# A change to a kernel

A Trainium2 kernel in raw Bass. Each change is traced through the code before it is run; then its result is given, and at the end why.

## The inputs

From the reference program:

~~~python
kernel_name = 'mk_gnn_resnorm_d2_gnn_r8_8beab9'
~~~

The reference program's inputs, by name, type and shape:

~~~text
x: float32 [6250, 128]
src: int32 [100000]
dst: int32 [100000]
edge_attr_16: float32 [100000, 16]
L0_gnn_W1: float32 [272, 128]
L0_gnn_b1: float32 [128]
L0_gnn_W2: float32 [128, 128]
L0_gnn_b2: float32 [128]
L0_gnn_W3: float32 [256, 128]
L0_gnn_b3: float32 [128]
L0_gnn_W4: float32 [128, 128]
L0_gnn_b4: float32 [128]
L1_gnn_eps: float32 []
L1_gnn_W1: float32 [128, 128]
L1_gnn_b1: float32 [128]
L1_gnn_W2: float32 [128, 128]
L1_gnn_b2: float32 [128]
L1_gnn_gamma: float32 [128]
L1_gnn_beta: float32 [128]
~~~

## The kernel

This version passes the check below. Parts that the changes do not touch are left out, as marked.

~~~python
from contextlib import ExitStack
import concourse.bass as bass
from concourse import mybir
ACT = mybir.ActivationFunctionType
ALU = mybir.AluOpType
AX_X = mybir.AxisListType.X
AX_XY = mybir.AxisListType.XY
F32 = mybir.dt.float32
I32 = mybir.dt.int32
ds = bass.ds
P = 128
D = 128
FE = 16
CH = 4
GE = CH * P
W = 64
# ... lines 17 to 22 left out
STEPS = 4
ROWS = 96
# ... lines 25 to 30 left out
PAD_DST = -1000.0
LN_EPS = 1e-5
def done(n):
    return n + 1 + START
def landed(n):
    return 16 * (n + 1) + START
def build(nc, x, src, dst, ef, W1, b1, W2, b2, W3, b3, W4, b4, eps, V1, c1, V2, c2, gamma, beta, out):
    N, E = x.shape[0], src.shape[0]
    NG = -(-E // GE)
    NPAIR = NG // 2
# ... lines 41 to 48 left out
    LAST_E = E - (NG - 1) * GE
    LAST_P = LAST_E // CH
    assert LAST_E % CH == 0
    GT = NG - P
# ... lines 53 to 55 left out
    NCH = ROWS * CH
# ... lines 57 to 64 left out
    with ExitStack() as ctx:
        def sb(name, shape, dt=F32):
            return ctx.enter_context(nc.sbuf_tensor(name, shape, dt))
        def sem(name):
            return ctx.enter_context(nc.semaphore(name))
        counters = {}
        def counter(name, engine):
            counters.setdefault(engine, []).append(sem(name))
            return counters[engine][-1]
        ident = sb("ident", [P, P])
# ... lines 75 to 84 left out
        w2 = sb("w2", [P, D])
        w2t = sb("w2t", [P, D])
        w3 = sb("w3", [P, 2, D])
        w23 = sb("w23", [P, D])
        cdeg = sb("cdeg", [P, D])
        w4 = sb("w4", [P, D])
# ... lines 91 to 97 left out
        b2_col = sb("b2_col", [P, 1])
# ... lines 99 to 104 left out
        dst_rows_f = sb("dst_rows_f", [P, 2, GE])
# ... lines 106 to 116 left out
        misfit_count = sb("misfit_count", [1, 1], I32)
        block_min = sb("block_min", [P, NBLK])
        block_of_row = sb("block_of_row", [ROWS, NBLK])
        row_min = sb("row_min", [ROWS, 1])
        sign = sb("sign", [ROWS, 3])
        block_base = sb("block_base", [1, NBLK], I32)
        chunk_min = sb("chunk_min", [P, 3])
        chunk_base = sb("chunk_base_col", [P, 3], I32)
# ... lines 125 to 131 stand in the diff
        S = sb("S", [P, NPAD])
        T = sb("T", [P, NPAD])
        xs = sb("xs", [P, 2, BT, D])
        xTs = sb("xTs", [P, 2, BN])
        As = sb("As", [P, 2, BT, D])
# ... lines 137 to 143 stand in the diff
        ef_s = sb("ef_s", [P, 2, 2 * CH * FE])
        oh = sb("oh", [P, 2, 2 * CH, PW])
# ... lines 146 to 150 left out
        hid = sb("hid", [P, 2 * P])
# ... lines 152 to 159 left out
        bank = [ctx.enter_context(nc.psum_tensor(f"bank{i}", [P, 512], F32)) for i in range(8)]
        turned_ps = bank[5][:, 2 * P:4 * P]
        iota_ps = bank[7][:, 0:PW]
# ... lines 163 to 170 stand in the diff
        rows_kept = S[:, 2 * OCT * DW:2 * OCT * DW + 2 * CH * D].rearrange("p (h n) -> p h n", h=2)
        src_hot = xT[:, 0:4 * OCT * P].rearrange("p (u t n) -> p u t n", u=2, t=2)
# ... lines 173 to 180 left out
        wef_in = sem("wef_in")
        w_in = sem("w_in")
# ... lines 183 to 189 stand in the diff
        iota_kept = sem("iota_kept")
        zeroed = sem("zeroed")
# ... lines 192 to 197 left out
        dst_turned = sem("dst_turned")
        dst_ready = sem("dst_ready")
        lo_made = sem("lo_made")
# ... lines 201 to 224 left out
        w2_turned = sem("w2_turned")
        w2_ready = sem("w2_ready")
        w23_ps = sem("w23_ps")
        w23_ready = sem("w23_ready")
        x_turned = counter("x_turned", "pe")
        xTs_made = counter("xTs_made", "act")
# ... lines 231 to 236 stand in the diff
        ef_turned = counter("ef_turned", "pe")
        efT_made = counter("efT_made", "act")
# ... lines 239 to 284 left out
        v_made = counter("v_made", "dve")
# ... lines 286 to 300 left out
        r_made = counter("r_made", "dve")
# ... lines 302 to 317 left out
        def of_pair(lag, body):
            return lag, NPAIR, body
        def of_unit(lag, body):
            def at_even(i, m, q):
                if m % 2 == 0:
                    body(i // 2 if isinstance(i, int) else q * 2 + m // 2)
            return lag, 2 * UNITS, at_even
# ... lines 325 to 328 left out
        def tile_of(n, m, q):
            if isinstance(n, int) and n >= UNITS - 4:
# ... lines 331 to 334 left out
        def skewed(items, stages):
            reach = max(stage[0] for stage in stages)
            for s in range(items + reach):
# ... lines 338 to 343 stand in the diff
                for lag, count, body in stages:
                    if 0 <= s - lag < count:
                        body(s - lag, (s - lag) % STEPS, (s - lag) // STEPS)
            def whole(t):
                first, last = t * STEPS, t * STEPS + STEPS - 1
                return last < limit and not any(first <= s <= last for s in special) and \
                    all(lag <= first and last - lag < count for lag, count, _ in stages)
            t = 0
            while t * STEPS < total:
# ... lines 353 to 358 stand in the diff
                            for lag, count, body in stages:
                                m = (p - lag) % STEPS
                                body(q * STEPS + (p - lag), m, q + (p - lag - m) // STEPS)
                    t = end
                else:
                    for s in range(t * STEPS, min(t * STEPS + STEPS, total)):
                        plain(s)
                    t += 1
# ... lines 367 to 369 left out
            skewed(NB + 1, [(lag, sized(body)) for lag, body in stages])
        def only_at(parts):
# ... lines 372 to 377 stand in the diff
            return not (isinstance(t, int) and t == 0)
        def tiles(j):
            return 2 if isinstance(j, int) and j == UNITS - 1 else 1
        def moved(n, j):
            return landed(n + (tiles(j) - 1))
        def last_pair(j):
            return min(2 * j + 3, NPAIR - 1) if isinstance(j, int) else 2 * j + 3
        def rsqrt_on_pool(j):
            return isinstance(j, int) and j >= FIRST_ON_POOL
# ... lines 387 to 434 left out
        SORTED = 62
        TURNS = (30, 31, 34, 35, 41, 42, 45, 46, 52, 53, 58, 59)
        SLOT_BLOCKS = [NB // 2 + 1, NB // 2]
        def row(a):
            return a.rearrange("(a n) -> a n", a=1)
# ... lines 440 to 443 left out
        def _(sp):
            start_counters(sp, "sp")
            def load_rows(rows, of, s):
                sp.dma_start(rows[:, 0, :], of[0:P * GE].rearrange("(g e) -> g e", e=GE)).then_inc(s, 16)
                sp.dma_start(rows[0:GT - 1, 1, :],
                             of[P * GE:(NG - 1) * GE].rearrange("(g e) -> g e", e=GE)).then_inc(s, 16)
                sp.dma_start(rows[GT - 1:GT, 1, 0:LAST_E], row(of[(NG - 1) * GE:E])).then_inc(s, 16)
                sp.dma_start(rows[GT - 1:GT, 1, LAST_E:GE], row(of[E - (GE - LAST_E):E])).then_inc(s, 16)
            def load_block(b, u, t, nt):
                sp.wait_ge(x_turned, done(b - 2))
                if nt == BT:
                    sp.dma_start(xs[:, u, :, :], x[0:NB * BN, :].rearrange("(n t p) d -> p n t d", t=BT, p=P)
                                 [:, ds(b, 1), :, :].rearrange("p a t d -> p (a t) d")).then_inc(x_in[u], 16)
                else:
                    sp.dma_start(xs[0:LAST_ROWS, u, 0, :], x[NB * BN:N, :]).then_inc(x_in[u], 16)
            def store_A(b, u, t, nt):
                sp.wait_ge(A_made, done(b))
                if nt == BT:
                    sp.dma_start(A_d[0:NB * BN, :].rearrange("(n t p) d -> p n t d", t=BT, p=P)
                                 [:, ds(b, 1), :, :].rearrange("p a t d -> p (a t) d"),
                                 As[:, u, :, :]).then_inc(A_out[u], 16)
                else:
# ... lines 466 to 484 stand in the diff
                    e0 = 2 * k * GE
                    sp.dma_start(to[:, 0, :], ef[e0:e0 + GE, :].rearrange("(p j) f -> p (j f)", j=CH)) \
                        .then_inc(ef_in[u], 16)
                    sp.dma_start(to[0:LAST_P, 1, :],
                                 ef[e0 + GE:E, :].rearrange("(p j) f -> p (j f)", j=CH)).then_inc(ef_in[u], 16)
                    sp.dma_start(to[LAST_P:P, 1, :],
                                 ef[0:GE - LAST_E, :].rearrange("(p j) f -> p (j f)", j=CH)) \
# ... lines 492 to 495 left out
            def load_weights():
                for to, of in ((w2[:, :], W2), (w3[:, :, :], W3.rearrange("(h k) n -> k h n", h=2)),
# ... lines 498 to 504 left out
                    sp.dma_start(to, of).then_inc(w_in, 16)
            def load_unit0(j, run=0):
                sp.wait_ge(xb_made, done(of_run(j, run) - 1))
                for tile, t, rows in tile_rows(j):
                    sp.dma_start(xt[0:rows, t, :], x[ds(tile * P, rows), :]).then_inc(xt_in, 16)
            def load_unit1(n, j, parity):
                sp.wait_ge(y_made, done(n - (1 if parity is None or tiles(j) > 1 else 2)))
                for tile, t, _ in tile_rows(j):
                    sp.dma_start(xt[:, place(t, parity, j), :], x1_d[tile_cols(tile), :]).then_inc(x1_in[parity or 0], 16)
            def store_chunks():
                sp.wait_ge(chunks_ready, 1)
                sp.dma_start(rel_d.rearrange("(q p) e -> p q e", p=P),
                             src_chunks.rearrange("p (q e) -> p q e", q=3)).then_inc(chunks_out, 16)
# ... lines 518 to 522 left out
            def load_octet(o, m, q):
# ... lines 524 to 526 left out
                sp.dma_start(src_bc[:, u, :], rel_d[ds(o * OCT, OCT), :].rearrange("c e -> (c e)").unsqueeze(0)
                             .to_broadcast([P, OCT * P])).then_inc(src_bc_in[u], 16)
# ... lines 529 to 541 left out
            def any_order():
                sp.dma_start(ef_s[:, 0, CH * FE:], ef[0:P * CH, :].rearrange("(p j) f -> p (j f)", j=CH)) \
                    .then_inc(ef_in[0], 16)
                with sp.Fori(0, NG - 1) as i:
                    load_any(i)
                load_any(NG - 1, LAST_P)
                all_units0(sp, load_unit0)
                sp.wait_ge(x1_out, landed(2 * NT - 1))
# ... lines 550 to 555 stand in the diff
            either_order(sp, ordered1, any_order)
        @block.gpsimd
        def _(pool):
            start_counters(pool, "pool")
            g = nc.gpsimd
            g.memset(ident[:, :], 0.0).then_inc(id_zero, 1)
# ... lines 562 to 570 left out
                g.iota(even_odd[:, t:t + 1], [[0, 1]], base=t, channel_multiplier=2,
                       allow_small_or_imprecise_dtypes=True)
# ... lines 573 to 583 stand in the diff
                for h in range(2):
                    shape = [P, CH, D]
                    g.tensor_tensor(terms_r[:, u, h, :, :], wef[:, :].unsqueeze(1).to_broadcast(shape),
                                    own_rows[:, h * CH:(h + 1) * CH].unsqueeze(2).to_broadcast(shape),
# ... lines 588 to 648 left out
        def _(act):
# ... lines 650 to 653 left out
            act.dma_start(wef[:, :], W1[2 * D:2 * D + FE, :].unsqueeze(0)
                          .to_broadcast([P // FE, FE, D])).then_inc(wef_in, 16)
            act.dma_start(b1_bc[:, :], row(b1).to_broadcast([P, D])).then_inc(wab_in, 16)
            def keep_xT(b, u, t, nt):
# ... lines 658 to 660 left out
                a.copy(xTs[:, u, 0:nt * P], bank[u][:, 0:nt * P]).then_inc(xTs_made, 1)
            blocks((0, keep_xT))
# ... lines 663 to 671 stand in the diff
                last.then_inc(xw_made, 1)
            def edge_features(k, m, q):
# ... lines 674 to 676 left out
                for h in range(2):
                    r = slice(h * W, (h + 1) * W)
                    a.copy(terms_l[r, u, h, :, :], bank[4][r, 0:P].unsqueeze(1).to_broadcast([W, CH, P]))
                    last = a.copy(terms_r[r, u, 1 - h, :, :], bank[4][r, P:2 * P].unsqueeze(1).to_broadcast([W, CH, P]))
# ... lines 681 to 688 left out
            def hidden0(j, run=0):
# ... lines 690 to 693 left out
                a.activation(hid[:, 0:n], bank[5][:, 0:n], ACT.Silu, bias=b3_col[:, :]).then_inc(hid_made, 1)
# ... lines 695 to 710 left out
            def store0(j, run=0):
# ... lines 712 to 719 left out
            def keep_rows(o, m, q):
                act.wait_ge(octet_ps, done(o - 1))
                for h in range(2):
                    act.wait_ge(rows_ps, done(2 * o + h))
                    a.copy(rows_kept[:, h, :], bank[h][:, :]).then_inc(rows_kept_made, 1)
            def hidden1(n, j, parity):
                act.wait_ge(z_ps, done(n))
                act.wait_ge(r_ps, done(n - (1 if parity is None or tiles(j) > 1 else 2)))
                at = 0 if parity is None or tiles(j) > 1 else parity * P
                w = tiles(j) * P
                a.activation(hid[:, at:at + w], bank[5][:, 0:w], ACT.Relu, bias=c1_col[:, :]).then_inc(z_made, 1)
            def store1(n, j, parity):
                act.wait_ge(o_made, done(n))
                for tile, t, rows in tile_rows(j):
                    act.dma_start(out[ds(tile * P, rows), :], ot[0:rows, t, :]).then_inc(o_out, 16)
# ... lines 735 to 738 left out
            def any_dst_term(j):
                act.wait_ge(any_b_out, landed(j - 1))
                a.copy(xw[:, :], xT[:, tile_cols(j)]).then_inc(any_xw_made, 1)
                act.wait_ge(any_b_ps, done(j))
                a.copy(any_b[:, :], bank[4][:, P:2 * P]).then_inc(any_b_made, 1)
                act.wait_ge(any_b_made, done(j))
                act.dma_start(B_d[tile_cols(j), :], any_b[:, :]).then_inc(any_b_out, 16)
            def any_messages(i):
                act.wait_ge(any_ef_turned, done(i))
                act.wait_ge(any_pre_ps, done(i - 1))
                a.copy(terms_l[0:W, 0, 0, 0, :], bank[4][0:W, 0:P]).then_inc(any_efT_made, 1)
# ... lines 750 to 752 left out
            def any_order():
                each_tile(act, any_dst_term)
# ... lines 755 to 761 stand in the diff
        @block.tensor
        def _(pe):
            start_counters(pe, "pe")
            mm = nc.tensor.matmul
            def turn_rows(rows_f, prep, banks_read, turned):
# ... lines 767 to 769 left out
                for q, n in ((0, P), (1, GT)):
# ... lines 771 to 795 left out
            def sum_misfits():
                pe.wait_ge(misfits_made, 5)
                pe.wait_ge(sums_added, done(SORTED - 4))
                mm(bank[2 + SORTED % 2][0:1, XW:XW + 5], ones[:, 0:1], misfits[:, :],
                   start=True, stop=True).then_inc(misfits_summed, 1)
            blocks((0, turn_x), (1, terms), (0, only_at({
                1: lambda: turn_rows(dst_rows_f, dst_prep, None, dst_turned), 2: spread_bases,
                NB: lambda: turn_rows(src_rows_f, src_prep, base_ready, src_turned)})))
            pe.wait_ge(A_made, done(NB))
            pe.wait_ge(src_ready, 1)
            pe.wait_ge(wef_ready, 4)
# ... lines 807 to 816 stand in the diff
                t = q * (STEPS // 2) + m // 2
                pe.wait_ge(ef_in[u], 16 * (t + (3 if is_last(k) else 1)))
                pe.wait_ge(efT_made, done(k - 1))
# ... lines 820 to 825 stand in the diff
                pe.wait_ge(ohT_made, done(2 * k + 1))
                for h in range(2):
                    g = 2 * k + h
                    pe.wait_ge(msg_made, done(g - 2))
                    for j in range(CH):
                        mm(bank[h][:, j * D:(j + 1) * D], terms_l[:, u, h, j, :], terms_r[:, u, h, j, :],
# ... lines 832 to 834 left out
                    mm(bank[h][:, :], ident[:, :], gath[:, slot, :], start=False, stop=True).then_inc(pre_ps, 1)
            def message_sums(k, m, q):
# ... lines 837 to 845 left out
            def hidden0(j, turned, run=0):
                pe.wait_ge(hid_made, done(of_run(j, run) - 1))
                pe.wait_ge(T_init, done(of_run(turned, run)))
                at, n = unit_cols(j), tiles(j) * P
                mm(bank[5][:, 0:n], w3[:, 0, :], xT[:, at], start=True, stop=False)
                mm(bank[5][:, 0:n], w23[:, :], S[:, at], start=False, stop=False)
                mm(bank[5][:, 0:n], cdeg[:, :], T[:, at], start=False, stop=True).then_inc(upd_ps, 1)
            def ordered_hidden0(j):
                pe.wait_ge(sums_added, done(last_pair(j)))
                hidden0(j, j - 2)
            def out0(j, run=0):
# ... lines 857 to 863 stand in the diff
                pe.wait_ge(x1_made, done(of_run(j, run)))
                pe.wait_ge(hid_made, done(of_run(hidden, run)))
                pe.wait_ge(T_init, done(of_run(j, run) - 1))
                for t in range(tiles(j)):
                    last = nc.tensor.transpose(turned_ps[:, t * P:(t + 1) * P], ot[:, t, :], ident[:, :])
                last.then_inc(x1_turned, 1)
            def ordered_turn_x1(j):
                turn_x1(j, min(j + 1, UNITS - 1) if isinstance(j, int) else j + 1)
# ... lines 872 to 874 left out
            def keys_to_columns(s, h, run):
                ps = sort_bank(s)
# ... lines 877 to 882 left out
            def keys_to_rows(s, h, run):
                ps = sort_bank(s)
# ... lines 885 to 890 left out
            def sources_to_chunks(s, h):
                ps = sort_bank(s)
# ... lines 893 to 915 left out
            def keys_taken(s, *_):
                if not isinstance(s, int):
                    return
                if s - 1 in TURNS:
                    pe.wait_ge(keys_read, TURNS.index(s - 1) + 1)
                elif s == SORTED + 1:
                    pe.wait_ge(misfits_added, 1)
            def neighbour_sums(k, m, q):
# ... lines 924 to 926 left out
                for c in range(2 * CH):
                    s = 2 * m + c // CH
                    if c % CH == 0:
                        pe.wait_ge(gathered[s], 16 * CH * (-(-(NPAIR - m) // STEPS) + q + 1))
# ... lines 931 to 958 left out
            def hidden1(n, j, parity):
                pe.wait_ge(z_made, done(n - 1))
                mm(bank[5][:, 0:tiles(j) * P], v1[:, :], T[:, unit_cols(j)], start=True, stop=True).then_inc(z_ps, 1)
            def ordered_hidden1(n, m, q):
                if isinstance(n, int) and n >= UNITS - 4:
                    pe.wait_ge(block_added, done(NBLK - 1))
                    pe.wait_ge(agg_added, done(NEAR - 1 if n == UNITS - 1 else STEPS - 1))
# ... lines 966 to 970 left out
            def out1(n, j, parity):
                pe.wait_ge(z_made, done(n))
                pe.wait_ge(r_made, done(n - 1))
# ... lines 974 to 982 left out
            def any_dst_term(j):
                pe.wait_ge(any_xw_made, done(j))
                pe.wait_ge(any_b_made, done(j - 1))
                mm(bank[4][:, P:2 * P], xw[:, :], wab[:, D:2 * D], start=True, stop=True).then_inc(any_b_ps, 1)
            def any_pre(i):
                pe.wait_ge(any_ef_in, landed(i))
                pe.wait_ge(any_efT_made, done(i - 1))
                nc.tensor.transpose(bank[4][:, 0:P], ef_s[:, 0, :], ident[:, :]).then_inc(any_ef_turned, 1)
# ... lines 991 to 999 left out
            def any_sums(rows, oh_ready, added, summed, n):
# ... lines 1001 to 1005 left out
                for j in range(CH):
                    last = mm(bank[2][0:1, P:2 * P], ones[:, 0:1], oh[:, 0, j, :], start=j == 0, stop=j == CH - 1)
                last.then_inc(summed, 1)
            def any_order():
                each_tile(pe, any_dst_term)
                pe.wait_ge(any_b_made, done(NT - 1))
                pe.wait_ge(ef_in[0], 16 * (NPAIR // 2 + 1))
                all_groups(pe, any_pre, lambda w, n: any_sums(msg, any_oh_made, any_added, any_ps, n))
                pe.wait_ge(any_added, done(NG * NT - 1))
                all_units0(pe, lambda j, run: hidden0(j, j - 1, run), out0, lambda j, run: turn_x1(j, j, run))
# ... lines 1016 to 1023 stand in the diff
            either_order(pe, ordered1, any_order)
        @block.vector
        def _(dve):
            start_counters(dve, "dve")
            ve_ = nc.vector
            def cols_of(turned, column, last_p):
                dve.wait_ge(turned, 1)
                for q, g0, n in ((0, 0, P), (1, P, GT - 1)):
                    ps = bank[6 + q][:, :].rearrange("p (j g) -> p g j", j=CH)
# ... lines 1033 to 1035 left out
            def to_float(rows, rows_f, landed, made):
                dve.wait_ge(landed, 16 * 4)
                ve_.tensor_copy(rows_f[:, 0, :], rows[:, 0, :])
                ve_.tensor_copy(rows_f[0:GT, 1, :], rows[0:GT, 1, :]).then_inc(made, 1)
            def keep_A(b, u, t, nt):
# ... lines 1041 to 1043 left out
                ve_.tensor_tensor(As[:, u, 0:nt, :], bank[2 + u][:, 0:nt * D].rearrange("p (t d) -> p t d", d=D),
                                  b1_bc[:, :].unsqueeze(1).to_broadcast([P, nt, D]), ALU.add).then_inc(A_made, 1)
# ... lines 1046 to 1049 left out
            def least_dst():
# ... lines 1051 to 1054 left out
                ve_.tensor_reduce(lo[0:GT, 1:2], dst_rows_f[0:GT, 1, :], AX_X, ALU.min).then_inc(lo_made, 1)
                dve.wait_ge(lo_made, 1)
# ... lines 1057 to 1060 left out
            def window_bases():
                cols_of(dst_turned, dst_col, LAST_P).then_inc(dst_ready, 1)
# ... lines 1063 to 1078 left out
            def find_misfits():
                dve.wait_ge(dst_ready, 1)
                ve_.tensor_tensor(past[:, :].rearrange("p (g j) -> p g j", j=CH),
                                  dst_col[:, :].rearrange("p (g j) -> p g j", j=CH),
                                  base_bc[:, 0:NG].unsqueeze(2).to_broadcast([P, NG, CH]),
                                  ALU.subtract).then_inc(past_made, 1)
                ve_.tensor_tensor(early[:, :], tile_end[:, :], pair_bc[:, :], ALU.subtract).then_inc(early_made, 1)
# ... lines 1086 to 1091 left out
            def relative_dst():
                ve_.tensor_tensor(dst_rel[:, :].rearrange("p (k c) -> p k c", c=2 * CH),
                                  dst_col[:, :].rearrange("p (k c) -> p k c", c=2 * CH),
                                  pair_bc[:, :].unsqueeze(2).to_broadcast([P, NPAIR, 2 * CH]), ALU.subtract)
                for h in range(2):
                    r = slice((1 - h) * W, (2 - h) * W)
                    last = ve_.tensor_scalar(node_col[r, :], by_pair[r, :, h], iota_p[r, :], float((h - 1) * W),
                                             ALU.add, ALU.add)
# ... lines 1100 to 1105 stand in the diff
            dve.wait_ge(wab_in, 16 * 2)
            blocks((1, keep_A),
# ... lines 1108 to 1112 left out
            dve.wait_ge(zeroed, 1)
            def weight_products():
# ... lines 1115 to 1125 stand in the diff
                    u = m % 2
                    dve.wait_ge(read, done(k - 2))
                    shape = [P, 2 * CH, PW]
                    ve_.tensor_tensor(oh[:, u, :, :], iota_ps.unsqueeze(1).to_broadcast(shape),
                                      dst_rel[:, ds((k + first) * (2 * CH), 2 * CH)].unsqueeze(2).to_broadcast(shape),
# ... lines 1131 to 1133 left out
            def sort_step(instruction):
                sort_count[0] += 1
                return instruction.then_inc(sort_steps, 1)
            def sort_wait():
                dve.wait_ge(sort_steps, sort_count[0])
            def find_blocks():
# ... lines 1140 to 1148 left out
                sort_step(ve_.tensor_scalar(sign[:, :], sign[:, :], 2.0, -1.0, ALU.mult, ALU.add))
                sort_wait()
                ve_.tensor_copy(block_base[:, :], block_min[0:1, :])
                sort_step(ve_.tensor_tensor(block_of_row[:, :], block_of_row[:, :], block_min[0:ROWS, :], ALU.mult))
                sort_wait()
                sort_step(ve_.tensor_reduce(row_min[:, :], block_of_row[:, :], AX_X, ALU.add))
                ve_.tensor_scalar(block_min[:, :], block_min[:, :], float(SHARED * P - DW), None, ALU.is_gt, ALU.add,
# ... lines 1156 to 1163 stand in the diff
                sort_wait()
                ve_.tensor_scalar(past[0:ROWS, 0:GE], rel, float(DW), None, ALU.is_ge, ALU.add,
                                  accum_out=misfits[0:ROWS, 2:3]).then_inc(misfits_made, 1)
# ... lines 1167 to 1228 left out
            def split_keys():
# ... lines 1230 to 1236 left out
                ve_.tensor_copy(key_cols, key_int).then_inc(cols_sorted, 1)
# ... lines 1238 to 1265 left out
            def sort_edges(s, *_):
# ... lines 1267 to 1331 left out
                    near_sources()
                elif s == SORTED:
# ... lines 1334 to 1347 stand in the diff
                at, at0, at1 = [dve.value_load(bases[0:1, ds(k, 1), i], min_val=0, max_val=NPAD - (W if i else PW))
                                for i in range(3)]
                dve.wait_ge(sums_ps, done(k))
                dve.wait_ge(sums_added, done(k - 1))
                ve_.tensor_tensor(S[:, ds(at, PW)], S[:, ds(at, PW)], bank[2 + u][:, 0:PW], ALU.add)
                ve_.tensor_tensor(T[0:1, ds(at0, W)], T[0:1, ds(at0, W)],
                                  bank[2 + u][0:1, PW + W:2 * PW], ALU.add).then_inc(deg_added, 1)
                dve.wait_ge(deg_added, done(k))
                ve_.tensor_tensor(T[0:1, ds(at1, W)], T[0:1, ds(at1, W)],
                                  bank[2 + u][0:1, PW:PW + W], ALU.add).then_inc(sums_added, 1)
            def add_neighbours(k, m, q):
# ... lines 1359 to 1363 left out
                dve.wait_ge(block_added, done(min(before, NBLK - 1) if isinstance(k, int) else before))
                ve_.tensor_tensor(T[:, ds(at, PW)], T[:, ds(at, PW)], bank[2 + u][:, 0:PW],
                                  ALU.add).then_inc(agg_added, 1)
            def add_block(o, m, q):
                if m == STEPS - 1:
# ... lines 1369 to 1371 left out
                    dve.wait_ge(agg_added, done(min(o + 1, NEAR - 1) if isinstance(o, int) else o + 1))
                    ve_.tensor_tensor(T[:, ds(at, DW)], T[:, ds(at, DW)], bank[4][:, 0:DW],
                                      ALU.add).then_inc(block_added, 1)
            def octet_one_hots(o, m, q):
                u = m % 2
                dve.wait_ge(src_bc_in[u], 16 * (q * (STEPS // 2) + m // 2 + 1))
# ... lines 1378 to 1398 left out
            def invert(j, w, made, made_count, inverted, inverted_count):
                dve.wait_ge(made, made_count)
                ve_.reciprocal(rstd[:, w, 0:tiles(j)], std[:, w, 0:tiles(j)]).then_inc(inverted, 1)
                dve.wait_ge(inverted, inverted_count)
                dve.nop(nofuse=True)
            def normalise(j, w, of, made):
                for t in range(tiles(j)):
# ... lines 1406 to 1413 stand in the diff
                t = slice(0, tiles(j))
                n = of_run(j, run)
                dve.wait_ge(xt_in, moved(j + run * NT, j))
                dve.wait_ge(x1_made, done(n - 1))
                ve_.scalar_tensor_tensor(out=v[:, t, :], in0=xt[:, t, :], scalar=2.0, in1=every_row(j, b4_bc),
# ... lines 1419 to 1425 stand in the diff
                    dve.wait_ge(pool_rstd_made, done(j - FIRST_ON_POOL))
                    normalise0(j)
# ... lines 1428 to 1437 left out
            def rows1(n, j, parity):
                w = slice(0, tiles(j))
                at = slice(place(0, parity, j), place(0, parity, j) + tiles(j))
                dve.wait_ge(x1_in[parity or 0], 16 * (turn_of(n, j, parity) + tiles(j)))
# ... lines 1442 to 1448 stand in the diff
                for t in range(tiles(j)):
                    last = ve_.scalar_tensor_tensor(out=nrm[:, 0, t, :], in0=v[:, t, :], scalar=mv[:, 0, t, 0:1],
                                                    in1=gamma_bc[:, :], op0=ALU.subtract, op1=ALU.mult)
# ... lines 1452 to 1454 left out
                for t in range(tiles(j)):
# ... lines 1456 to 1463 left out
                ve_.scalar_tensor_tensor(out=y[:, w, :], in0=nrm[:, 1, w, :], scalar=0.0, in1=xt[:, at, :],
                                         op0=ALU.max, op1=ALU.add).then_inc(y_made, 1)
# ... lines 1466 to 1485 left out
            def add_tile(w, n, moved, oh_ready, summed, added, layer):
# ... lines 1487 to 1498 left out
                to = T if layer else S
                ve_.tensor_tensor(to[:, at], to[:, at], bank[2][:, 0:P], ALU.add).then_inc(added, 1)
            def any_terms(i):
# ... lines 1502 to 1505 left out
                ve_.tensor_tensor(pre[:, :], gath[:, 0, :], gath[:, 1, :], ALU.add).then_inc(any_ab_made, 1)
                dve.wait_ge(any_ab_made, done(i))
                dve.wait_ge(any_pre_ps, done(i))
                ve_.tensor_tensor(pre[:, :], bank[0][:, :], pre[:, :], ALU.add).then_inc(any_pre_made, 1)
            def any_order():
# ... lines 1511 to 1513 left out
                all_units0(dve, rows0, norm0)
                dve.wait_ge(T_init, done(2 * UNITS - 1))
                dve.wait_ge(x1_out, landed(2 * NT - 1))
                all_groups(dve, lambda i: pick(i, any1_moved, any1_copied, any1_staged), lambda w, n: add_tile(
                    w, n, any1_moved, any1_oh_made, any1_ps, any1_added, 1))
                all_units1(dve, rows1, norm1, norm2)
            steps(dve, NPAIR - 2, range(2, SORTED + 1), at_steps({5: weight_products}), of_unit(9, rows0),
                  of_pair(1, windows), of_pair(1, one_hots(0, sums_ps, oh_made)),
                  of_pair(3, add_sums), of_unit(9, ordered_norm0), (0, NPAIR, sort_edges))
            either_order(dve, ordered1, any_order)
_INS = ['x', 'src', 'dst', 'edge_attr_16', 'L0_gnn_W1', 'L0_gnn_b1', 'L0_gnn_W2', 'L0_gnn_b2', 'L0_gnn_W3',
# ... lines 1525 to 1542 left out
~~~

## The check

Each version is built for the chip and then run in the instruction-level simulator with its race detector on. The run must end, and the outputs must be finite and agree with the reference within bounds. A version can fail by a data race, a semaphore race, a deadlock, NaN or inf, wrong values, a read of memory that it has not written, or a refusal by the build. The simulator fills memory that was never written with NaN and refuses most reads of bytes that still belong to an earlier tile.

## Change 1, to the kernel above

~~~diff
--- before.py
+++ after.py
@@ -125,7 +125,7 @@
         chunk_bases = sb("chunk_bases", [1, NCH], I32)
         dst_of = sb("dst_of", [P, NCH])
         even_odd = sb("even_odd", [P, 2])
-        no_dst = sb("no_dst", [W, GE - LAST_E], I32)
+        no_dst = sb("no_dst", [1, GE - LAST_E])
         bases = sb("bases", [1, NPAIR, 4], I32)
         node_col = sb("node_col", [P, NPAIR])
         xT = sb("xT", [P, NPAD])
@@ -137,7 +137,9 @@
         idx = sb("idx", [P, 2, CH], I32)
         xw = sb("xw", [P, 2 * W])
         gath = sb("gath", [P, RING, CH * D])
-        dst_bc = sb("dst_bc", [P, 2, GE], I32)
+        sort_buf = sb("sort_buf", [P, 2, GE])
+        one_of_pair = sb("one_of_pair", [P, P])
+        pair_hot = sb("pair_hot", [P, 2, P])
         terms_l = sb("terms_l", [P, 2, 2, CH, P])
         terms_r = sb("terms_r", [P, 2, 2, CH, D])
         deg_col = sb("deg_col", [P, DEEP])
@@ -163,8 +165,12 @@
         high_ps = bank[7][:, XW:2 * XW]
         iota1_ps = bank[7][:, 0:DW]
         key_rows = src_rows_f[0:ROWS, 0, :]
-        key_cols = dst_rows_f[:, 0, 0:NCH]
-        src_chunks = dst_rows_f[:, 1, 0:NCH]
+        key_cols = sort_buf[:, 0, 0:NCH]
+        src_chunks = sort_buf[:, 1, 0:NCH]
+        hnew_bank = bank[4][:, 2 * P:4 * P]
+        dst_ps = bank[6]
+        w2_ps = bank[5][:, 2 * P:4 * P]
+        cdeg_ps = bank[4][0:1, 2 * P:3 * P]
         key_int = src_rows[:, 0, 0:NCH]
         rel_int = src_rows[:, 1, 0:NCH]
         dst_hot = S[:, 0:2 * OCT * DW].rearrange("p (u c n) -> p u c n", u=2, c=OCT)
@@ -183,7 +189,8 @@
         x_in = [sem(f"x_in{u}") for u in range(2)]
         A_out = [sem(f"A_out{u}") for u in range(2)]
         gathered = [sem(f"gathered_{s}") for s in range(RING)]
-        dst_bc_in = [sem(f"dst_bc_in{u}") for u in range(2)]
+        no_dst_in = sem("no_dst_in")
+        one_of_pair_made = sem("one_of_pair_made")
         ef_in = [sem(f"ef_in{u}") for u in range(2)]
         id_zero = sem("id_zero")
         consts = sem("consts")
@@ -231,6 +238,7 @@
         xT_kept = counter("xT_kept", "dve")
         ab_ps = counter("ab_ps", "pe")
         A_made = counter("A_made", "dve")
+        dst_spread = counter("dst_spread", "pe")
         ohT_made = counter("ohT_made", "dve")
         oh_made = counter("oh_made", "dve")
         xw_made = counter("xw_made", "act")
@@ -338,6 +346,7 @@
                 for lag, body in stages:
                     if 0 <= s - lag < items:
                         body(s - lag, (s - lag) % 2, (s - lag) // 2)
+        loop_from = [0]
         def steps(eng, limit, special, *stages):
             total = max(lag + count for lag, count, _ in stages)
             def plain(s):
@@ -353,6 +362,7 @@
                 end = t
                 while whole(end):
                     end += 1
+                loop_from[0] = t * STEPS
                 if end - t > 1:
                     with eng.Fori(t, end) as q:
                         for p in range(STEPS):
@@ -372,6 +382,8 @@
             return lambda i, *_: parts[i]() if isinstance(i, int) and i in parts else None
         def at_steps(parts):
             return 0, NPAIR, only_at(parts)
+        def half_of(k):
+            return (k if isinstance(k, int) else loop_from[0]) // (P // 2)
         def is_last(k):
             return isinstance(k, int) and k == NPAIR - 1
         def again(t):
@@ -466,19 +478,13 @@
                     sp.dma_start(A_d[NB * BN:NPAD, :], As[:, u, 0, :]).then_inc(A_out[u], 16)
             blocks((0, load_block), (0, only_at({0: lambda: load_rows(dst_rows, dst, dst_in),
                                                      1: lambda: load_rows(src_rows, src, src_in)})), (3, store_A))
+            def mark_no_dst():
+                sp.wait_ge(lo_made, 1)
+                sp.wait_ge(dst_turned, 1)
+                sp.dma_start(dst_rows_f[GT - 1:GT, 1, LAST_E:GE], no_dst[:, :]).then_inc(no_dst_in, 16)
             def load_pair(k, m, q):
                 u = m % 2
                 last = is_last(k)
-                sp.wait_ge(ohT_made, done(2 * k - 3))
-                for h in range(2):
-                    to = dst_bc[(1 - h) * W:(2 - h) * W, u, :]
-                    if last and h:
-                        sp.dma_start(to[:, 0:LAST_E], row(dst[(NG - 1) * GE:E]).to_broadcast([W, LAST_E])) \
-                            .then_inc(dst_bc_in[u], 16)
-                        sp.dma_start(to[:, LAST_E:GE], no_dst[:, :]).then_inc(dst_bc_in[u], 16)
-                    else:
-                        sp.dma_start(to, row(dst[ds((2 * k + h) * GE, GE)]).to_broadcast([W, GE])) \
-                            .then_inc(dst_bc_in[u], 16)
                 sp.wait_ge(ef_turned, done(k - 2))
                 to = ef_s[:, u, :].rearrange("p (h f) -> p h f", h=2)
                 if last:
@@ -550,6 +556,7 @@
                 all_units1(sp, load_unit1)
                 sp.wait_ge(o_out, landed(NT - 1))
             sp.wait_ge(consts, 1)
+            mark_no_dst()
             steps(sp, NPAIR - 2, (1, SORTED, SORTED + 1), of_unit(9, load_unit0), of_pair(0, load_pair),
                   at_steps({1: load_weights, SORTED: store_chunks, SORTED + 1: load_bases}))
             sp.wait_ge(chunk_bases_in, 16)
@@ -573,11 +580,11 @@
             g.memset(misfits[:, :], 0.0)
             g.memset(lo[:, :], 0.0)
             g.memset(dst_col[:, (NG - 1) * CH:], PAD_DST)
+            g.memset(no_dst[:, :], PAD_DST)
             pool.wait_ge(id_zero, 1)
             g.affine_select(out=ident[:, :], in_=ident[:, :], compare_op=ALU.not_equal, fill=1.0, base=0,
                             pattern=[[-1, P]], channel_multiplier=1).then_inc(consts, 1)
             g.memset(cdeg[:, :], 0.0)
-            g.memset(no_dst[:, :], int(PAD_DST))
             pool.wait_ge(own_rows_made, 1)
             pool.wait_ge(wef_in, 16)
             for u in range(2):
@@ -663,9 +670,13 @@
             act.wait_ge(xT_kept, done(NB))
             act.wait_ge(wef_ready, 4)
             act.wait_ge(base_ready, 1)
+            act.wait_ge(one_of_pair_made, 1)
             def window_x(k, m, q):
                 u = m % 2
                 act.wait_ge(ef_turned, done(k - 1))
+                act.wait_ge(dst_spread, done(k - 2))
+                a.copy(pair_hot[:, u, :].rearrange("p (h n) -> p h n", h=2),
+                       one_of_pair[:, ds(2 * k - half_of(k) * P, 2)].unsqueeze(2).to_broadcast([P, 2, W]))
                 for h in range(2):
                     at = act.value_load(bases[0:1, ds(k, 1), 1 + h], min_val=0, max_val=NPAD - W)
                     last = a.copy(xw[:, (1 - h) * W:(2 - h) * W], xT[:, ds(at, W)])
@@ -755,7 +766,7 @@
                 all_groups(act, any_messages)
                 all_units0(act, hidden0, std0, store0, start_T)
                 all_units1(act, hidden1, std1, std2, store1)
-            steps(act, NPAIR - 2, (), of_unit(8, hidden0), of_unit(10, store0), of_unit(11, start_T),
+            steps(act, NPAIR - 2, (P // 2,), of_unit(8, hidden0), of_unit(10, store0), of_unit(11, start_T),
                   of_pair(1, edge_features), of_pair(0, window_x), of_pair(2, messages),
                   of_unit(9, lambda j: None if rsqrt_on_pool(j) else std0(j)))
             either_order(act, ordered1, any_order)
@@ -807,10 +818,10 @@
             pe.wait_ge(xT_kept, done(NB))
             def weight_products():
                 pe.wait_ge(w_in, 16 * 13)
-                nc.tensor.transpose(bank[6][:, 0:D], w2[:, :], ident[:, :]).then_inc(w2_turned, 1)
+                nc.tensor.transpose(w2_ps[:, 0:D], w2[:, :], ident[:, :]).then_inc(w2_turned, 1)
                 pe.wait_ge(w2_ready, 1)
-                mm(bank[6][:, D:2 * D], w2t[:, :], w3[:, 1, :], start=True, stop=True)
-                mm(bank[6][0:1, 2 * D:3 * D], b2_col[:, :], w3[:, 1, :], start=True, stop=True).then_inc(w23_ps, 1)
+                mm(w2_ps[:, D:2 * D], w2t[:, :], w3[:, 1, :], start=True, stop=True)
+                mm(cdeg_ps, b2_col[:, :], w3[:, 1, :], start=True, stop=True).then_inc(w23_ps, 1)
                 pe.wait_ge(w23_ready, 1)
             def turn_ef(k, m, q):
                 u = m % 2
@@ -820,6 +831,11 @@
                 nc.tensor.transpose(bank[4][:, 0:P], ef_s[:, u, :], ident[:, :])
                 pe.wait_ge(xw_made, done(k))
                 mm(bank[4][:, P:2 * P], xw[:, :], wab[:, D:2 * D], start=True, stop=True).then_inc(ef_turned, 1)
+            def spread_dst(k, m, q):
+                pe.wait_ge(ohT_made, done(2 * k - 1))
+                pe.wait_ge(xw_made, done(k))
+                mm(dst_ps[:, :], pair_hot[:, m % 2, :], dst_rows_f[:, half_of(k), :],
+                   start=True, stop=True).then_inc(dst_spread, 1)
             def pre_sums(k, m, q):
                 u = m % 2
                 pe.wait_ge(efT_made, done(k))
@@ -857,7 +873,7 @@
                 pe.wait_ge(hid_made, done(of_run(j, run)))
                 pe.wait_ge(v_made, done(of_run(j, run) - 1))
                 for t in range(tiles(j)):
-                    last = mm(bank[6][:, t * D:(t + 1) * D], hid[:, t * P:(t + 1) * P], w4[:, :],
+                    last = mm(hnew_bank[:, t * D:(t + 1) * D], hid[:, t * P:(t + 1) * P], w4[:, :],
                               start=True, stop=True)
                 last.then_inc(hnew_ps, 1)
             def turn_x1(j, hidden, run=0):
@@ -1016,8 +1032,10 @@
                 all_groups(pe, any_gathered, lambda w, n: any_sums(gath, any1_oh_made, any1_added, any1_ps, n))
                 pe.wait_ge(any1_added, done(NG * NT - 1))
                 all_units1(pe, hidden1, out1)
-            steps(pe, NPAIR - 2, (4,) + TURNS + tuple(s + 1 for s in TURNS) + (SORTED, SORTED + 1),
-                  of_pair(1, turn_ef), of_pair(2, pre_sums), (0, NPAIR, keys_taken), of_pair(3, message_sums),
+            pe.wait_ge(no_dst_in, 16)
+            steps(pe, NPAIR - 2, (4,) + TURNS + tuple(s + 1 for s in TURNS) + (SORTED, SORTED + 1, P // 2),
+                  of_pair(1, turn_ef), of_pair(2, pre_sums), of_pair(1, spread_dst), (0, NPAIR, keys_taken),
+                  of_pair(3, message_sums),
                   at_steps({4: weight_products}),
                   of_unit(10, ordered_turn_x1), of_unit(8, out0), of_unit(7, ordered_hidden0),
                   (0, NPAIR, turn_keys))
@@ -1100,6 +1118,9 @@
                 last.then_inc(rel_ready, 1)
                 to_float(src_rows, src_rows_f, src_in, src_prep)
             dve.wait_ge(consts, 1)
+            by_two = [a[:, :].rearrange("p (k h) -> p k h", h=2) for a in (one_of_pair, ident)]
+            ve_.tensor_copy(by_two[0][:, :, 0], by_two[1][:, :, 1])
+            ve_.tensor_copy(by_two[0][:, :, 1], by_two[1][:, :, 0]).then_inc(one_of_pair_made, 1)
             ve_.tensor_reduce(own_rows[:, :], ident[:, :].rearrange("p (q f) -> p q f", f=FE), AX_X,
                               ALU.add).then_inc(own_rows_made, 1)
             least_dst()
@@ -1115,11 +1136,11 @@
                 dve.wait_ge(w_in, 16 * 13)
                 ve_.tensor_scalar_add(one_eps[:, :], one_eps[:, :], 1.0).then_inc(one_eps_made, 1)
                 dve.wait_ge(w2_turned, 1)
-                ve_.tensor_copy(w2t[:, :], bank[6][:, 0:D]).then_inc(w2_ready, 1)
+                ve_.tensor_copy(w2t[:, :], w2_ps[:, 0:D]).then_inc(w2_ready, 1)
                 dve.wait_ge(w23_ps, 1)
-                ve_.tensor_copy(w23[:, :], bank[6][:, D:2 * D])
+                ve_.tensor_copy(w23[:, :], w2_ps[:, D:2 * D])
                 dve.wait_ge(zeroed, 1)
-                ve_.tensor_copy(cdeg[0:1, :], bank[6][0:1, 2 * D:3 * D]).then_inc(w23_ready, 1)
+                ve_.tensor_copy(cdeg[0:1, :], cdeg_ps).then_inc(w23_ready, 1)
             dve.wait_ge(iota_kept, 1)
             def one_hots(first, read, made):
                 def body(k, m, q):
@@ -1156,8 +1177,8 @@
                                   accum_out=misfits[:, 3:4]).then_inc(misfits_made, 1)
             def make_keys():
                 sort_wait()
-                rel = dst_rows_f[0:ROWS, 0, :]
-                sort_step(ve_.tensor_scalar(rel, rel, row_min[:, :], None, ALU.subtract))
+                rel = sort_buf[0:ROWS, 0, :]
+                sort_step(ve_.tensor_scalar(rel, dst_rows_f[0:ROWS, 0, :], row_min[:, :], None, ALU.subtract))
                 sort_wait()
                 sort_step(ve_.scalar_tensor_tensor(out=key_rows, in0=key_rows, scalar=float(REL), in1=rel,
                                                    op0=ALU.mult, op1=ALU.add))
@@ -1334,14 +1355,13 @@
                     count_misfits()
             def windows(k, m, q):
                 u = m % 2
-                t = q * (STEPS // 2) + m // 2
-                dve.wait_ge(dst_bc_in[u], 32 * (t + 1) + (16 if is_last(k) else 0))
+                dve.wait_ge(dst_spread, done(k))
                 dve.wait_ge(pre_ps, done(2 * k - 3))
                 dve.wait_ge(sums_ps, done(k - DEEP))
                 for h in range(2):
                     r = slice((1 - h) * W, (2 - h) * W)
                     ve_.tensor_scalar(terms_l[r, u, h, :, :],
-                                      dst_bc[r, u, :].rearrange("n (p j) -> n j p", j=CH), node_col[r, ds(k, 1)],
+                                      dst_ps[r, :].rearrange("n (p j) -> n j p", j=CH), node_col[r, ds(k, 1)],
                                       None, ALU.is_equal, ALU.add, accum_out=deg_col[r, m:m + 1]).then_inc(ohT_made, 1)
             def add_sums(k, m, q):
                 u = m % 2
@@ -1406,8 +1426,8 @@
                     last = ve_.tensor_scalar(ot[:, t, :], of[:, t, :], mv[:, w, t, 0:1], rstd[:, w, t:t + 1],
                                              ALU.subtract, ALU.mult)
                 last.then_inc(made, 1)
-            def of_bank(j):
-                return bank[6][:, 0:tiles(j) * D].rearrange("p (t d) -> p t d", d=D)
+            def of_bank(j, ps):
+                return ps[:, 0:tiles(j) * D].rearrange("p (t d) -> p t d", d=D)
             def every_row(j, row_bc):
                 return row_bc[:, :].unsqueeze(1).to_broadcast([P, tiles(j), D])
             def rows0(j, run=0):
@@ -1419,7 +1439,7 @@
                                          op0=ALU.mult, op1=ALU.add).then_inc(xb_made, 1)
                 dve.wait_ge(xb_made, done(n))
                 dve.wait_ge(hnew_ps, done(n))
-                ve_.tensor_tensor(v[:, t, :], of_bank(j), v[:, t, :], ALU.add).then_inc(v_made, 1)
+                ve_.tensor_tensor(v[:, t, :], of_bank(j, hnew_bank), v[:, t, :], ALU.add).then_inc(v_made, 1)
                 stats(n, j, 0, v, v_made, st_made, mv_made)
             def ordered_norm0(j):
                 if rsqrt_on_pool(j):
@@ -1442,7 +1462,7 @@
                 ve_.tensor_tensor(v[:, w, :], xt[:, at, :], every_row(j, c2_bc), ALU.add).then_inc(rb_made, 1)
                 dve.wait_ge(rb_made, done(n))
                 dve.wait_ge(r_ps, done(n))
-                ve_.tensor_tensor(v[:, w, :], of_bank(j), v[:, w, :], ALU.add).then_inc(r_made, 1)
+                ve_.tensor_tensor(v[:, w, :], of_bank(j, bank[6]), v[:, w, :], ALU.add).then_inc(r_made, 1)
                 stats(n, j, 0, v, r_made, rst_made, rmv_made)
             def norm1(n, j, parity):
                 invert(j, 0, rstd1_made, done(n), rinv_made, done(n))
~~~

### Trace

1. The hunks, in order.
 - `no_dst` becomes a [1, GE-LAST_E] F32 row.
 - `dst_bc` goes; `sort_buf`, `one_of_pair` and `pair_hot` arrive.
 - `key_cols` and `src_chunks` move to `sort_buf`. New PSUM names: `hnew_bank` (bank 4, columns 256-511), `dst_ps` (bank 6), `w2_ps` (bank 5, 256-511), `cdeg_ps` (bank 4, row 0, 256-383).
 - Semaphores: `dst_bc_in` goes; `no_dst_in`, `one_of_pair_made` and counter `dst_spread` arrive.
 - `loop_from` and `half_of` are added.
 - SP: `mark_no_dst` added, broadcast loads removed from `load_pair`.
 - Pool: `no_dst` memset moved ahead of `consts`.
 - ACT: `window_x` writes `pair_hot`; special step 64 added.
 - PE: weight products and `out0` change banks; `spread_dst` added; special step 64 added.
 - DVE: `one_of_pair` copies, new banks for weight products, `make_keys` into `sort_buf`, `windows` reads `dst_ps`, `of_bank` takes a bank.

2. Space: `dst_bc` and `sort_buf` are both 4096 bytes per partition. New are 512 + 1024 bytes, against the removed `no_dst`. Growth is about 1.5 KiB or less; the total cannot be formed from the printed lines.

3. Does the one-hot select the right row? `by_two[0][:, :, 0]` takes `ident` column 2k+1, and slot 1 takes column 2k. `pair_hot` columns 0-63 select row 2k+1 and columns 64-127 row 2k. `windows` uses `r = slice((1 - h) * W, (2 - h) * W)`: h=1 (group 2k+1) is partitions 0-63, h=0 is 64-127. They match. At k=0 the columns are 0 and 1; at k=64, 128 - 128 = 0. Correct.

4. Does `half_of` hold in the loops? Step 64 is special on ACT and PE, so tile 16 (steps 64-67) is plain. The PE's k=63 at step 64 gives half 0 and k=64 at step 65 gives 1. A loop from tile 17 has `loop_from` at 68 or more, and 68 // 64 = 1; its smallest k on PE is 67. Earlier loops stop before step 64, giving 0. Closed.

5. Semaphores of the spread. `window_x(k)` waits `dst_spread` done(k-2), issued at PE step k-1. ACT writes `pair_hot` before the `xw` copy that carries `xw_made`; ACT is strict FIFO by the Trainium skill's queue notes, and `spread_dst(k)` waits `xw_made` done(k). `spread_dst(k)` waits `ohT_made` done(2k-1), both halves of `windows(k-1)`. `windows(k)` waits `dst_spread` done(k). In `spread_dst`'s `ohT_made` wait, k=0 waits only on the start value; k=1 waits done(1), from `windows(0)`. `pre_sums(k)` at PE step k+2 waits for `windows(k)`, whose spread was issued a step earlier. No cycle appears.

6. Padding and bank 6. Pool writes `no_dst` before its `consts` increment, and SP waits `consts`. `mark_no_dst` waits `lo_made` (the reduction has read the rows) and `dst_turned` (the transpose has read them). PE waits `no_dst_in` 16 for a single DMA, the full count. `src_ready` is waited before the spread begins. In layer 0 bank 6 now has only the spread writer and `windows` reader, which alternate. `make_keys` now leaves `dst_rows_f` intact, which the spread needs. Closed.

7. Are all rows that the spread reads written? The moving operand is `dst_rows_f[:, half_of(k), :]`, 128 partitions. The writers for half 1 are `ve_.tensor_copy(rows_f[0:GT, 1, :], ...)` and the padding DMA to row GT-1. If GT is below 128, rows GT to 127 have no printed writer, and from k=64 on the spread would read memory that it has not written. Some Pool memsets are left out, so this stays a strong suspicion rather than a certainty. `src_chunks` formerly wrote part of that half, and no longer does.

8. Bank 4 in the weight products. PE step 4 issues `turn_ef(3)`, which writes bank 4 columns 0-255, then `pre_sums(2)`, which waits `efT_made` done(2), then later `weight_products`, which writes `cdeg_ps` in bank 4. ACT's `edge_features(3)` reads `bank[4][r, 0:P]` and `bank[4][r, P:2 * P]` after `ef_turned`. Does anything hold `cdeg_ps` until `efT_made` done(3)? The printed waits there are `w_in` and `w2_ready`, neither of which covers `edge_features(3)`. That wait falls to `turn_ef(4)`, a step later. The columns differ but bank and quadrant 0 are shared, and the Trainium skill's PSUM page says a TensorE write and a ScalarE read of one bank and quadrant collide even at disjoint columns.

9. Bank 4 in `out0`, the same question on every unit. Take j=2, PE step 12. `turn_ef(11)` writes bank 4 and increments `ef_turned`. `out0(2)` then waits `hid_made` done(2) and `v_made` done(1), and writes `hnew_bank`. ACT's step 12 runs `hidden0(2)` first, giving `hid_made`, and only afterwards `edge_features(11)`. So both waits of `out0` can be met while ACT is reading columns 0-255 of bank 4. `turn_x1(1)`, issued before it, waits for `x1_made`, `hid_made` and `T_init` of earlier units; none carries `efT_made` 11. `message_sums` is partly left out, but handles pair 9.

10. The reverse direction: `hnew_ps` releases DVE's `rows0(2)`, which reads `hnew_bank`. PE goes on to `turn_ef(12)`, whose printed body waits `ef_in`, `efT_made` done(11) and `xw_made`, and never `v_made`. PE may write bank 4 while DVE reads it, and ACT's `edge_features` may read bank 4 beside DVE; the same page counts read against read too. The former home, bank 6, had no edge-feature traffic.

11. Is bank-level ordering kept elsewhere? On bank 5 it is: `hidden0` waits `T_init` of j-2 and `turn_x1` waits `hid_made` of the next unit, although `turned_ps` and the hidden sums use disjoint columns. `w2_ps` at step 4 precedes the first `hidden0` at step 7, and PE holds for `w23_ready`, so bank 5 is clean. Bank 4 received no matching waits.

12. Other operands: the spread's output is 512 fp32 columns, one bank. GpSimd writes only SBUF. DVE takes one PSUM tensor plus a pointer scalar in the same partitions. `out1` and `rows1` keep bank 6 for layer 1. No refusal is visible.

13. Ranking: the bank 4 sharing is met first, from step 4 and then at every unit, with PE, ACT and DVE unordered on one bank. The possible unwritten rows of half 1 come only at k=64 and depend on left-out lines. The forecast is a race reported as a PSUM bank conflict on bank 4.

Verdict before the run: it fails with a data race (chance of passing: 17 in 100).

### Result

The version failed with a data race.

~~~text
PsumBankConflict: PSUM bank conflict (core 0): PE WRITE(bank4) and the earlier Activation READ(bank4) both use PSUM bank 4, partitions 0-31, and nothing orders them: the earlier instruction is Activation instruction #46 and engine PE is only synchronized with Activation instructions through #44.
Prior Instruction I-6821 : ACT TensorCopy out=[dt.float32@terms_r_set+1536:[[2048, 64], [1, 512]]] in=[dt.float32@bank4_set+128:[[512, 64], [0, 4], [1, 128]]] 
Current Instruction I-9207 :  PE Matmult out=[dt.float32@bank4_set+256:[[512, 1], [1, 128]]] in=[dt.float32@w3_set+128:[[256, 128], [1, 128]], dt.float32@b2_col_set:[[1, 128], [1, 1]]] start_tensor_calc=True stop_tensor_calc=True tile_size=(128, 32) tile_position=(0, 0)  update:S[w23_ps]++1
~~~

## Trying a fix

Steps 8 to 10 found this. The Matmult with `w23_ps` writes `cdeg_ps`; Activation #46 is an `edge_features` copy of `bank[4]` into `terms_r`, while PE knows only #44. `cdeg_ps` needs an ordered bank; `hnew_bank` needs `efT_made` before its write and `v_made` before the next `turn_ef`.

~~~diff
--- before.py
+++ after.py
@@ -171,5 +171,5 @@
         dst_ps = bank[6]
         w2_ps = bank[5][:, 2 * P:4 * P]
-        cdeg_ps = bank[4][0:1, 2 * P:3 * P]
+        cdeg_ps = bank[5][0:1, 0:P]
         key_int = src_rows[:, 0, 0:NCH]
         rel_int = src_rows[:, 1, 0:NCH]
@@ -829,4 +829,6 @@
                 pe.wait_ge(ef_in[u], 16 * (t + (3 if is_last(k) else 1)))
                 pe.wait_ge(efT_made, done(k - 1))
+                if not isinstance(k, int) or k >= 8:
+                    pe.wait_ge(v_made, done(min(t - 4, UNITS - 1) if isinstance(k, int) else t - 4))
                 nc.tensor.transpose(bank[4][:, 0:P], ef_s[:, u, :], ident[:, :])
                 pe.wait_ge(xw_made, done(k))
@@ -835,5 +837,6 @@
                 pe.wait_ge(ohT_made, done(2 * k - 1))
                 pe.wait_ge(xw_made, done(k))
-                mm(dst_ps[:, :], pair_hot[:, m % 2, :], dst_rows_f[:, half_of(k), :],
+                n = GT if half_of(k) else P
+                mm(dst_ps[:, :], pair_hot[0:n, m % 2, :], dst_rows_f[0:n, half_of(k), :],
                    start=True, stop=True).then_inc(dst_spread, 1)
             def pre_sums(k, m, q):
@@ -884,4 +887,7 @@
                     last = nc.tensor.transpose(turned_ps[:, t * P:(t + 1) * P], ot[:, t, :], ident[:, :])
                 last.then_inc(x1_turned, 1)
+            def ordered_out0(j):
+                pe.wait_ge(efT_made, done(min(2 * j + 7, NPAIR - 1) if isinstance(j, int) else 2 * j + 7))
+                out0(j)
             def ordered_turn_x1(j):
                 turn_x1(j, min(j + 1, UNITS - 1) if isinstance(j, int) else j + 1)
@@ -1038,5 +1044,5 @@
                   of_pair(3, message_sums),
                   at_steps({4: weight_products}),
-                  of_unit(10, ordered_turn_x1), of_unit(8, out0), of_unit(7, ordered_hidden0),
+                  of_unit(10, ordered_turn_x1), of_unit(8, ordered_out0), of_unit(7, ordered_hidden0),
                   (0, NPAIR, turn_keys))
             either_order(pe, ordered1, any_order)
~~~

At step 2j+8 the last transpose is pair 2j+7, whose copies `ordered_out0` now awaits; `turn_ef(2j+8)` awaits the DVE read of unit j, and `cdeg_ps` precedes every hidden sum in bank 5. The matmul over `0:GT` also removes the likely unwritten read of step 7. Printed waits show no cycle: `rows0(j)` needs only work issued earlier. Left-out waits of `edge_features`, `store0` and the sort could still close one, the main risk. Chance of passing: 77 in 100.

The patched version passed the check.

The run confirms the order on bank 4 and a bank 5 place for `cdeg_ps`; the patched version was not run on a chip. The patch cures the fault and keeps the change. It gives up PE run-ahead: `out0` waits for ACT's copies, and `turn_ef` for DVE's `rows0`. No run tested the `0:GT` hunk or the `out0` waits alone. That hunk guesses, from step 7, at rows whose writers may be left out.

## Why change 1 failed

The deciding rule, in the message and on the Trainium skill's PSUM page, is order by bank and quadrant, not by address. Before the change these products went to bank 6, which carried no edge-feature traffic. A chip would be harmed whenever the two accesses overlap: that page gives error 1004 and wrong reads even at disjoint columns.

The trace in hindsight. Two details are false, and neither bears on the verdict. Step 2 speaks of the removed `no_dst`, but that tensor stays, with the same bytes per partition, so nothing offsets the 512 + 1024 new bytes. Step 9 says that `turn_x1(1)` waits on earlier units, but its `hid_made` wait is for unit 2 itself; ACT gives that before `edge_features(11)`, so the step's conclusion holds. Step 8 decided it, and the failing run settles only this.

The `out0` sharing in steps 9 and 10 was not reached, because the check stopped earlier; the printed waits support it. The patched version keeps `hnew_bank` in bank 4 and orders it in both directions. Its pass shows that these waits suffice in the check, and not that each one was needed.

Step 7 rested on left-out lines (other memsets). The patched version reads only rows `0:GT` of half 1, so rows from GT on, if unwritten, cannot reach the sum there; whether the failing version would have met them stays open.

To carry over. When a change moves a result into free columns of another PSUM bank, list every engine that uses that bank in those quadrants, in that step or in any step that can overlap it, and look for an order, by a direct wait or through a chain of waits, between every two accesses from different engines. Disjoint columns do not protect.
